# A change to a kernel

A Trainium2 kernel in raw Bass. Each change is traced through the code before it is run; then its result is given, and at the end why.

## The inputs

The reference program's inputs, by name, type and shape:

~~~text
x: float32 [32, 32, 512]
ctx_1024: float32 [32, 257, 512]
mask_BxS2_bf0: bool [32, 257]
L0_xattn_Wq: float32 [512, 1024]
L0_xattn_bq: float32 [1024]
L0_xattn_Wk: float32 [512, 1024]
L0_xattn_bk: float32 [1024]
L0_xattn_Wv: float32 [512, 1024]
L0_xattn_bv: float32 [1024]
L0_xattn_Wo: float32 [1024, 512]
L0_xattn_bo: float32 [512]
L0_attn_w_qkv: float32 [3072, 512]
L0_attn_w_gate: float32 [1024, 512]
L0_attn_w_out: float32 [512, 1024]
L0_ffn_gate_w: float32 [64, 512]
L0_ffn_w_gate: float32 [64, 384, 512]
L0_ffn_w_up: float32 [64, 384, 512]
L0_ffn_w_down: float32 [64, 512, 384]
L1_xattn_Wq: float32 [1024, 512]
L1_xattn_bq: float32 [1024]
L1_xattn_Wk: float32 [1024, 512]
L1_xattn_bk: float32 [1024]
L1_xattn_Wv: float32 [1024, 512]
L1_xattn_bv: float32 [1024]
L1_xattn_Wo: float32 [512, 1024]
L1_xattn_bo: float32 [512]
L1_attn_Wq: float32 [512, 512]
L1_attn_Wk: float32 [512, 512]
L1_attn_Wv: float32 [512, 512]
L1_attn_Wo: float32 [512, 512]
L1_ffn_W_experts: float32 [8, 512, 512]
L1_ffn_b_experts: float32 [8, 512]
L1_ffn_W_router: float32 [8, 512]
L1_ffn_b_router: float32 [8]
~~~

## The kernel

This version passes the check below. Parts that the changes do not touch are left out, as marked.

~~~python
from contextlib import ExitStack, contextmanager
import concourse.bass as bass
from concourse import mybir
F32 = mybir.dt.float32
BF16 = mybir.dt.bfloat16
I32 = mybir.dt.int32
U32 = mybir.dt.uint32
U8 = mybir.dt.uint8
ALU = mybir.AluOpType
ACT = mybir.ActivationFunctionType
AX = mybir.AxisListType
P = 128
B, S, D = 32, 32, 512
TILES = B * S // P
SEQS = P // S
KD = D // P
NCTX = 257
TAIL = NCTX - S
H = 16
DH = 64
HD = H * DH
BANK = 512
EXPERTS, TOPK, CAP, INTER = 64, 8, 128, 384
EXPERTS1, TOPK1 = 8, 2
SLOTS = 4
ROUND = 8
# ... lines 27 to 33 left out
class Count:
    def __init__(self):
        self.n, self.i, self.per = 0, None, 0
    def add(self, k=1):
        self.n += k
    def value(self, back=0):
        n = self.n - back
        return n if self.i is None else self.i * self.per + n
@contextmanager
def rounds(eng, n, per):
    starts = [c.n for c, _ in per]
    with eng.Fori(0, n) as i:
        for c, k in per:
            c.i, c.per = i, k
        yield i
    for (c, k), start in zip(per, starts):
        assert c.n == start + k, (c.n - start, k)
        c.i, c.per, c.n = None, 0, start + k * n
def wait(eng, sem, value):
    if not isinstance(value, int) or value > 0:
        eng.wait_ge(sem, value)
class Counts:
# ... lines 56 to 64 stand in the diff
        self.cross, self.gated, self.rope = cross, gated, rope
        self.width = H * dh
        self.halves = self.width // BANK
        self.chunks = self.width // P
        self.parts = 3 - self.halves
# ... lines 70 to 75 left out
        self.per_proj = self.parts + len(self.early) + len(self.late) + 1
        self.per_tp = 4 + 2 * self.halves + 2
def build(nc, t):
    with ExitStack() as ctx:
        def sb(name, words, dt=F32):
            return ctx.enter_context(nc.sbuf_tensor(name, [P, words], dt))[:, :]
        def sem(name):
            return ctx.enter_context(nc.semaphore(name))
        def carve(buf, base, *sizes):
            for n in sizes:
                assert base + n <= buf.shape[1], (base, n)
                yield buf[:, base:base + n]
                base += n
        x = sb("x", TILES * D)
        arena = sb("arena", 33280)
        work = sb("work", 14464)
        small = sb("small", 1240)
        ident = sb("ident", P)
        psum = ctx.enter_context(nc.psum_tensor("psum", [P, 8 * BANK], F32))[:, :]
        bank = [psum[:, n * BANK:(n + 1) * BANK] for n in range(8)]
        PROJ, SCORE, TP = 0, 2, 6
        W = KD * HD
# ... lines 98 to 101 left out
        wk1, wv1, qp, ut = carve(arena, 0, W, W, KD * H * P, KD * H * P)
        wo1, wq1, bo1 = carve(arena, 24576, W, W, D)
# ... lines 104 to 107 left out
        xn, xnT = carve(work, 0, D, D)
        (ctxh, q, k, v, gate, qT, kT, s, pT, tail0, tail1, rest) = carve(
            work, 2 * D, D, HD, HD, HD, HD, HD, HD, H * P, H * P, KD * TAIL, KD * TAIL, D)
# ... lines 111 to 114 left out
        (logit, prob, sel, ranked, chosen, wsel, wrest, eq, selb, cumb, posm, slotinfo, iota128,
         onehot0, onehot1, xg0, xg1, xgT0, xgT1, gtanh, hid0, hid1, y0, y1,
         stats_all, mv_all, var_all, half_all, root_all, step_all) = carve(
            work, 2 * D, EXPERTS, EXPERTS, EXPERTS, TOPK, TOPK, EXPERTS, EXPERTS, TOPK * EXPERTS,
            EXPERTS // 2, EXPERTS // 2, TILES * EXPERTS, TILES * EXPERTS * INFO // 2, CAP,
            TILES * CAP // 2, TILES * CAP // 2, D, D, D, D, INTER, INTER, INTER, D, D,
            6 * TILES, 2 * TILES, TILES, TILES, TILES, TILES)
        chosen_u = chosen.bitcast(U32)
# ... lines 123 to 133 stand in the diff
            at[0] += n
            assert at[0] <= 1240, at
            return small[:, at[0] - n:at[0]]
        stats, mv, var, half, root, step = some(6), some(2), some(1), some(1), some(1), some(1)
        negmax, total, inv, restp = some(H), some(H), some(H), some(H)
        blockmask, causal, apart = some(P), some(P), some(P)
        keymask = some(TILES * S)
        keymask_u8 = some(TILES * S // 4)
        csum = some(KD * SEQS)
        top, rsum, rinv = some(1), some(1), some(1)
# ... lines 144 to 154 stand in the diff
                                         "k1", "v1", "q1", "o1", "ctx_last", "bias_q1", "bias1", "bo1", "rope", "alibi", "aq1", "ak1", "av1", "ao1",
                                         "tables1", "experts1")}
        s_ctxh, s_tail_used = sem("ctx_head_loaded"), sem("ctx_tail_summed")
        s_tail = [sem("ctx_tail_even_loaded"), sem("ctx_tail_odd_loaded")]
        s_rest = sem("ctx_rest_ready")
        s_ready = sem("small_tables_ready")
        s_xn = sem("xn_ready")
# ... lines 162 to 167 stand in the diff
        s_out = sem("stored")
        s_xn_d, s_x_d, s_x_back = sem("xn_rows_written"), sem("x_rows_written"), [sem("x_tile0_back"), sem("x_back")]
        s_logit, s_exp, s_sel = sem("logits_ready"), sem("routing_exp_ready"), sem("choice_ready")
        s_ew = [sem(f"expert_weights_{j}") for j in range(SLOTS)]
        s_onehot, s_idx, s_slot = sem("onehot_ready"), sem("slots_full"), sem("slots_ready")
        s_gather = [sem("gathered_even"), sem("gathered_odd")]
        s_xgt, s_xgt_free = sem("slots_turned"), sem("slots_turned_taken")
        s_g, s_gu, s_gtanh, s_h = sem("gate_full"), sem("up_full"), sem("expert_tanh_ready"), sem("hidden_ready")
        s_y, s_y_ready = sem("down_full"), sem("down_ready")
# ... lines 177 to 183 stand in the diff
        attn0 = Attention("attn0", DH, {"q": "qkv0", "gate": "gate0", "out": "out0"}, gated=True)
        attn1 = Attention("attn1", D // H, {"q": "aq1", "k": "ak1", "v": "av1", "out": "ao1"}, rope=True)
        weights = {(attn1, "q"): awq1, (attn1, "k"): awk1, (attn1, "v"): awv1, (attn1, "out"): awo1, (xattn0, "q"): wq0, (xattn0, "k"): wk0, (xattn0, "v"): wv0, (xattn0, "rest"): wv0,
                   (xattn0, "out"): wo0, (attn0, "gate"): wgate0, (attn0, "out"): wout0}
        for n, which in enumerate("qkv"):
            weights[attn0, which] = wqkv0[:, n * W:(n + 1) * W]
        def moving(st, which, half_):
# ... lines 191 to 202 stand in the diff
            for j, src in enumerate(pieces):
                done = nc.tensor.transpose(to[:, j * P:(j + 1) * P], src, ident[:, :])
            done.then_inc(s_tp, 1)
            c.tp.add()
        def pe_turn_xn(pe, c, parts, banks=2):
            c.xn.add()
            wait(pe, s_xn, c.xn.value())
            n = KD // parts
            for part in range(parts):
                def emit(to):
                    for j in range(n):
                        at = (part * n + j) * P
                        done = nc.tensor.transpose(to[:, j * P:(j + 1) * P], xn[:, at:at + P], ident[:, :])
                    return done
                pe_project(pe, c, emit, banks)
        def attention_pe(pe, st, c):
            def projections(blocks, first=False):
                for which, half_ in blocks:
# ... lines 221 to 234 left out
                    def emit(to):
                        for j in range(KD):
                            done = nc.tensor.matmul(to, src[:, j * P:(j + 1) * P], w[:, j, :],
                                                    start=(j == 0), stop=(j == KD - 1))
                        return done
                    pe_project(pe, c, emit)
            def turn_probs():
                for g in st.order:
                    c.p.add()
                    wait(pe, s_p, c.p.value())
                    pe_transpose(pe, c, [s[:, (4 * g + j) * P:(4 * g + j + 1) * P] for j in range(4)])
            def first_half(first=False):
# ... lines 247 to 249 left out
                wait(pe, s_proj_free, c.proj.value())
                projections(st.early, first)
            def turn_qk():
                wait(pe, s_proj_free, c.proj.value(len(st.late)))
# ... lines 254 to 257 left out
            def scores(turned):
                wait(pe, s_tp_free, turned)
                for h in range(H):
                    ch, off = divmod(h * st.dh, P)
# ... lines 262 to 267 left out
            def values():
                for m, g in enumerate(st.order):
                    wait(pe, s_tp_free, c.tp.value(3 - m))
                    for n in range(4 * g, 4 * g + 4):
                        at = st.places[n] * st.dh
# ... lines 273 to 275 left out
            def turn_out():
                c.o.add()
                wait(pe, s_o_ready, c.o.value())
                n = st.chunks // 2
                for part in range(2):
                    pe_transpose(pe, c, [o[:, (part * n + j) * P:(part * n + j + 1) * P] for j in range(n)])
            def project_out():
                wait(pe, s_tp_free, c.tp.value())
                w = weights[st, "out"].rearrange("p (k n) -> p k n", k=st.chunks)
                def emit(to):
                    for j in range(st.chunks):
                        done = nc.tensor.matmul(to, oT[:, j * P:(j + 1) * P], w[:, j, :],
                                                start=(j == 0), stop=(j == st.chunks - 1))
                    return done
                pe_project(pe, c, emit)
            first_half(True)
            wait(pe, s_proj_free, c.proj.value(1))
# ... lines 293 to 298 left out
            with rounds(pe, TILES - 1, counts):
# ... lines 300 to 302 left out
                turned = turn_qk()
# ... lines 304 to 310 left out
        def route_pe(pe, c):
            def tile():
                pe_turn_xn(pe, c, 2)
                wait(pe, s_proj_free, c.proj.value())
# ... lines 315 to 324 left out
                wait(pe, s_sel, c.sel.value())
# ... lines 326 to 330 left out
        def experts_pe(pe, c):
            def slots_of(e, r):
# ... lines 333 to 335 left out
                for j in range(TILES):
                    at = ROUND * r + e
# ... lines 338 to 350 left out
            def gate_up(e, r):
                wait(pe, s_ew[e % SLOTS], 32 * r + 16 * (e // SLOTS) + 16)
                wait(pe, s_xgt_free, ROUND * r + e + 1)
                for m in range(2):
                    w = slots[e % SLOTS][:, m * KD * INTER:(m + 1) * KD * INTER]
                    to = bank[e % 2 * 2 + m]
                    for n in range(INTER // P):
                        for j in range(KD):
                            at = j * INTER + n * P
# ... lines 360 to 386 left out
        def cross_pe(pe, c):
            qpv = qp.rearrange("p (c b n) -> p c b n", c=KD, b=SEQS)
            utv = ut.rearrange("p (c h n) -> p c h n", c=KD, h=H)
            def project_q(behind):
                wait(pe, s_proj_free, c.proj.value(behind))
                w = wq1.rearrange("p (k n) -> p k n", k=KD)
                for half_ in range(2):
                    def emit(to):
                        for j in range(KD):
                            done = nc.tensor.matmul(to, xnT[:, j * P:(j + 1) * P], w[:, j, half_ * BANK:(half_ + 1) * BANK],
                                                    start=(j == 0), stop=(j == KD - 1))
                        return done
                    pe_project(pe, c, emit)
            def turn_q():
                for half_ in range(2):
# ... lines 402 to 427 stand in the diff
                for rt in range(4):
                    for j in range(KD):
                        done = nc.tensor.matmul(bank[SCORE + rt][:, 0:NCTX], qpv[:, j, b, rt * P:(rt + 1) * P],
                                                ctxT[b % 2][:, j * NCTX:(j + 1) * NCTX], start=(j == 0), stop=(j == KD - 1))
                    done.then_inc(s_s, 1)
# ... lines 433 to 444 stand in the diff
                            at = kc * D + j * P
                            done = nc.tensor.matmul(to, ctxr[b % 2][:, at:at + P], pT1[:, kc * 4 * P:(kc + 1) * 4 * P],
                                                    start=(kc == 0), stop=(kc == 1))
                        return done
                    pe_project(pe, c, emit)
# ... lines 450 to 471 stand in the diff
                pe_project(pe, c, emit)
# ... lines 473 to 495 stand in the diff
            pe_turn_xn(pe, c, 1)
# ... lines 497 to 508 stand in the diff
        def moe1_pe(pe, c):
            pe.wait_ge(s_w["experts1"], 16 * EXPERTS1)
            pe.wait_ge(s_w["tables1"], 16 * TABLES1)
            wait(pe, s_proj_free, c.proj.value())
            def tile():
                pe_turn_xn(pe, c, 2, 4)
                wait(pe, s_proj_free, c.proj.value())
                def product(w, n):
                    def emit(to):
                        for j in range(KD):
                            done = nc.tensor.matmul(to[:, 0:n], xnT[:, j * P:(j + 1) * P], w[:, j * n:(j + 1) * n],
                                                    start=(j == 0), stop=(j == KD - 1))
                        return done
# ... lines 522 to 526 left out
                wait(pe, s_wmat, c.wmat.value())
                pe_transpose(pe, c, [wmat])
                wait(pe, s_tp_free, c.tp.value())
# ... lines 530 to 551 left out
        def layernorm(dve, i):
# ... lines 553 to 561 left out
            nc.vector.tensor_scalar(xn, xt, mv[:, 0:1], root, ALU.subtract, ALU.mult).then_inc(s_xn, 1)
# ... lines 563 to 573 left out
        def dve_take(dve, c, op, banks=2):
            c.proj.add()
            wait(dve, s_proj, c.proj.value())
            op(bank[PROJ + (c.proj.n - 1) % banks]).then_inc(s_proj_free, 1)
# ... lines 578 to 586 left out
        def attention_dve(dve, st, c):
            def take(blocks, then=lambda n: None):
                for n, (which, half_) in enumerate(blocks):
                    part = slice(half_ * BANK, (half_ + 1) * BANK)
                    def op(src):
                        if which in "qk" and st.rope:
                            to, at = {"q": (q, 0), "k": (k, 2 * D)}[which]
                            cos, sin = rope[:, at:at + D], rope[:, at + D:at + 2 * D]
                            swapped = gate[:, 0:D] if which == "q" else gate[:, D:2 * D]
                            turned = swapped.rearrange("p (n two) -> p n two", two=2)
                            pairs, sins = (a.rearrange("p (n two) -> p n two", two=2) for a in (src, sin))
                            nc.vector.tensor_tensor(to[:, part], src, cos, ALU.mult)
                            for n in range(2):
                                nc.vector.tensor_tensor(turned[:, :, n], pairs[:, :, 1 - n], sins[:, :, n], ALU.mult)
                            dve.drain()
                            return nc.vector.tensor_tensor(to[:, part], to[:, part], swapped, ALU.add)
                        if which == "q":
                            if st.cross:
                                return nc.vector.scalar_tensor_tensor(q[:, part], src, st.dh ** -0.5, bq0[:, part],
                                                                      ALU.mult, ALU.add)
                            return nc.vector.tensor_scalar(q[:, part], src, st.dh ** -0.5, None, ALU.mult)
                        if which == "gate":
                            return nc.vector.tensor_copy(gate[:, part], src)
                        if which == "rest":
                            return nc.vector.scalar_tensor_tensor(vrest[:, part], bv0[:, part], float(TAIL), src,
                                                                  ALU.mult, ALU.add)
                        to = {"k": k, "v": v}[which]
                        if st.cross:
                            return nc.vector.tensor_tensor(to[:, part], src, {"k": bk0, "v": bv0}[which][:, part], ALU.add)
                        return nc.vector.tensor_copy(to[:, part], src)
# ... lines 617 to 621 left out
            def sum_tail(b):
# ... lines 623 to 626 left out
                if b == SEQS - 1:
                    dve.drain()
                    nc.vector.tensor_copy(rest.rearrange("p (c n) -> p c n", n=S),
                                          csum.unsqueeze(2).broadcast_to([P, KD * SEQS, S])).then_inc(s_rest, 1)
            def take_early():
                take(st.early, sum_tail if st.cross else lambda n: None)
            def mask_scores(i):
# ... lines 634 to 639 left out
                for m, g in enumerate(st.order):
                    c.s.add()
                    wait(dve, s_s, c.s.value())
                    part = s[:, 4 * g * P:4 * (g + 1) * P].rearrange("p (h n) -> p h n", h=4)
# ... lines 644 to 727 left out
        def route_dve(dve, c):
            def normalise(i):
                xt = x[:, bass.ds(i * D, D)]
                wait(dve, s_xn_d, i * 16)
                nc.vector.tensor_scalar(xn, xt, mv_all[:, bass.ds(i * 2, 1)], root_all[:, bass.ds(i, 1)],
                                        ALU.subtract, ALU.mult).then_inc(s_xn, 1)
            def choose(i, meanwhile=lambda: None):
# ... lines 735 to 740 left out
                wait(dve, s_exp, c.route.value())
# ... lines 742 to 759 left out
                nc.vector.tensor_copy(selb, sel).then_inc(s_sel, 1)
# ... lines 761 to 783 left out
        def experts_dve(dve, c):
            posv = posm.rearrange("p (t e) -> p t e", t=TILES)
            def ask(e, r):
                wait(dve, s_idx, ROUND * r + e - 1)
                at = ROUND * r + e
# ... lines 789 to 792 left out
                nc.vector.tensor_tensor(onehot[e % 2].rearrange("p (t n) -> p t n", t=TILES),
                                        iota128.unsqueeze(1).broadcast_to([P, TILES, CAP]),
                                        place.broadcast_to([P, TILES, CAP]), ALU.is_equal).then_inc(s_onehot, 1)
# ... lines 796 to 810 left out
            def silu_up(e, r):
# ... lines 812 to 815 left out
                nc.vector.scalar_tensor_tensor(hid[e % 2], gtanh, 0.5, bank[e % 2 * 2 + 1][:, 0:INTER],
                                               ALU.mult, ALU.mult).then_inc(s_h, 1)
            def take_down(e, r):
                wait(dve, s_scatter, 128 * r + 16 * (e - 2) + 16)
                wait(dve, s_y, ROUND * r + e + 1)
                nc.vector.tensor_scalar(y[e % 2], bank[5 + e % 2], wslot[:, e % ROUND:e % ROUND + 1], None,
                                        ALU.mult).then_inc(s_y_ready, 1)
# ... lines 823 to 837 left out
        def cross_dve(dve, c):
            qpv = qp.rearrange("p (c b h n) -> p c b h n", c=KD, b=SEQS, h=H)
            utv = ut.rearrange("p (c h b n) -> p c h b n", c=KD, h=H, b=SEQS)
            def take_q():
                for half_ in range(2):
                    part = slice(half_ * BANK, (half_ + 1) * BANK)
                    dve_take(dve, c, lambda src: nc.vector.scalar_tensor_tensor(
                        q1[:, part], src, DH ** -0.5, bq1[:, part], ALU.mult, ALU.add))
            def keys_bias():
                dve.drain()
                nc.vector.tensor_tensor(qk, q1, bk1, ALU.mult)
                dve.drain()
                nc.vector.tensor_reduce(ctok, qk.rearrange("p (h n) -> p h n", h=H), AX.X, ALU.add)
                dve.drain()
                for b in range(SEQS):
# ... lines 853 to 859 stand in the diff
                for rt in range(4):
                    c.s.add()
                    wait(dve, s_s, c.s.value())
                    nc.vector.tensor_reduce(negmax[:, rt:rt + 1], bank[SCORE + rt][:, 0:NCTX], AX.X, ALU.max, negate=True)
                dve.drain()
                cb = crow[:, b * 4:b * 4 + 4]
# ... lines 866 to 905 stand in the diff
                dve.drain()
# ... lines 907 to 929 stand in the diff
            layernorm(dve, 0)
            dve.wait_ge(s_w["bias_q1"], 16)
            nc.vector.tensor_scalar(bq1, bq1, DH ** -0.5, None, ALU.mult)
            dve.drain()
# ... lines 934 to 949 stand in the diff
            nc.vector.tensor_copy(step, step).then_inc(s_end["xattn1"], 1)
        def moe1_dve(dve, c):
            dve.wait_ge(s_w["tables1"], 16 * TABLES1)
            nc.vector.memset(wmat, 0.0)
            dve.drain()
            def tile(i):
# ... lines 956 to 961 left out
                wait(dve, s_exp, c.route.value())
# ... lines 963 to 988 left out
        def act_take(act, c, to):
            c.tp.add()
            wait(act, s_tp, c.tp.value())
            src = bank[TP + (c.tp.n - 1) % 2]
            nc.scalar.copy(to, src[:, 0:to.free_size()]).then_inc(s_tp_free, 1)
        def attention_act(act, st, c):
# ... lines 995 to 998 left out
            def exps():
                if st.gated:
                    c.gate.add()
                    wait(act, s_gate, c.gate.value())
                    nc.scalar.activation(gate, gate, ACT.Tanh, scale=0.5).then_inc(s_gate_tanh, 1)
                for m, g in enumerate(st.order):
                    c.sm.add()
                    wait(act, s_sm, c.sm.value())
                    if m == 3 and st.cross:
                        nc.scalar.activation(restp, restp, ACT.Exp)
                    for n in range(4 * g, 4 * g + 4):
                        part = s[:, n * P:(n + 1) * P]
                        done = nc.scalar.activation(part, part, ACT.Exp, bias=negmax[:, n:n + 1],
                                                    accum_out=total[:, n:n + 1])
                    done.then_inc(s_p, 1)
# ... lines 1014 to 1032 left out
        def route_act(act, c):
            with rounds(act, TILES, [(c.route, 1)]) as i:
                act.wait_ge(s_xn, i + 2 * TILES + 1)
                act.dma_start(xn_d[bass.ds(i * P, P), :], xn).then_inc(s_xn_d, 16)
                c.route.add()
                wait(act, s_logit, c.route.value())
                nc.scalar.activation(prob, logit, ACT.Exp, bias=top, accum_out=rsum).then_inc(s_exp, 1)
        def experts_act(act, c):
            def turned(e, r):
                wait(act, s_xgt, ROUND * r + e + 1)
                nc.scalar.copy(xgT[e % 2], bank[4]).then_inc(s_xgt_free, 1)
            def tanh(e, r):
                wait(act, s_h, ROUND * r + e)
                wait(act, s_g, ROUND * r + e + 1)
                nc.scalar.activation(gtanh, bank[e % 2 * 2][:, 0:INTER], ACT.Tanh, scale=0.5).then_inc(s_gtanh, 1)
# ... lines 1048 to 1050 left out
            def eight(r, final):
                for e in range(ROUND):
                    if not (final and e >= ROUND - 1):
                        tanh(e + 1, r)
                    if not (final and e >= ROUND - 2):
                        turned(e + 2, r)
            with act.Fori(0, EXPERTS // ROUND - 1) as r:
# ... lines 1058 to 1085 stand in the diff
            def tile():
                c.route.add()
                wait(act, s_logit, c.route.value())
                nc.scalar.activation(prob1, logit1, ACT.Exp, bias=top, accum_out=rsum).then_inc(s_exp, 1)
# ... lines 1090 to 1128 left out
        def _(pool):
# ... lines 1130 to 1132 left out
            pool.wait_ge(s_end["attn0"], 1)
# ... lines 1134 to 1153 left out
            def scatter(e, r):
# ... lines 1155 to 1157 left out
                pool.indirect_dma_start(x_d, bass.IndirectOffsetOnAxis(
                    ap=sidx.bitcast(U32)[:, e % ROUND:e % ROUND + 1], axis=0), y[e % 2], None,
                    bounds_check=B * S - 1, oob_is_err=False, compute_op=ALU.add).then_inc(s_scatter, 16)
# ... lines 1161 to 1174 left out
        def _(sp):
# ... lines 1176 to 1178 left out
            def load_row(to, name, s_):
                sp.dma_start(to, t[name].partition_broadcast(P)).then_inc(s_, 16)
            def load_head(i):
                sp.dma_start(ctxh, t["ctx_head"][bass.ds(i * P, P), :]).then_inc(s_ctxh, 16)
            def load_tail(b, i):
                sp.dma_start(tail[b % 2], t["ctx_tail"][bass.ds((i * SEQS + b) * P, P), :]).then_inc(s_tail[b % 2], 16)
# ... lines 1185 to 1198 left out
            sp.dma_start(keymask_u8.bitcast(U8), t["mask"]).then_inc(s_const, 16)
# ... lines 1200 to 1206 left out
            def load_tile(i, projected):
                for b in range(SEQS):
                    if b == 2:
                        sp.wait_ge(s_proj, projected)
                        load_head(i)
                    sp.wait_ge(s_tail_used, i * SEQS + b - 1)
# ... lines 1213 to 1217 left out
            sp.wait_ge(s_proj, TILES * xattn0.per_proj - len(xattn0.late) - 1)
            load(wgate0, "gate0", KD, s_w["gate0"])
            load(wout0, "out0", HD // P, s_w["out0"])
            sp.wait_ge(s_end["xattn0"], 1)
# ... lines 1222 to 1224 left out
            for j in range(SLOTS):
                if j == 2:
                    sp.wait_ge(s_end["attn0"], 1)
                sp.dma_start(slots[j], t["experts0"][j * P:(j + 1) * P, :]).then_inc(s_ew[j], 16)
            with sp.Fori(1, EXPERTS // SLOTS) as r:
                for j in range(SLOTS):
                    sp.wait_ge(s_y, r * 4 - 3 + j)
                    sp.dma_start(slots[j], t["experts0"][bass.ds((r * SLOTS + j) * P, P), :]).then_inc(s_ew[j], 16)
            sp.wait_ge(s_scatter, 16 * EXPERTS)
# ... lines 1234 to 1249 stand in the diff
                if isinstance(i, int) and b < 2:
                    load_columns(b, i * SEQS + b)
                    load_rows(b, i * SEQS + b)
                    return
                sp.wait_ge(s_s, (i * SEQS + b - 1) * 4 + before_s)
                load_columns(b, i * SEQS + b)
                sp.wait_ge(s_proj, i * CROSS_TILE + before + mixed[b - 2] if b >= 2
                           else (i - 1) * CROSS_TILE + before + mixed[b + 2])
                load_rows(b, i * SEQS + b)
            load_ctx(0, 0)
            load_ctx(1, 0)
            sp.dma_start(x[:, D:].rearrange("p (t d) -> p t d", t=TILES - 1),
# ... lines 1262 to 1281 stand in the diff
            sp.dma_start(alibi, t["alibi"]).then_inc(s_w["alibi"], 16)
            sp.wait_ge(s_end["xattn1"], 1)
            load(awv1, "av1", KD, s_w["av1"])
# ... lines 1285 to 1292 left out
            with sp.Fori(0, TILES) as i:
                sp.wait_ge(s_final, i + 1)
                sp.dma_start(t["out"][bass.ds(i * P, P), :], x[:, bass.ds(i * D, D)]).then_inc(s_out, 16)
            sp.wait_ge(s_out, 16 * TILES)
def kernel(**inputs):
# ... lines 1298 to 1305 left out
    ctxT = ctx.reshape(B, NCTX, KD, P).transpose(0, 3, 2, 1)
# ... lines 1307 to 1312 left out
    arrays = {
# ... lines 1314 to 1316 left out
        "mask": np.repeat(a["mask_BxS2_bf0"][:, :S].reshape(TILES, SEQS, S).transpose(1, 0, 2),
                          S, axis=0).reshape(P, TILES * S),
# ... lines 1319 to 1336 left out
    arrays.update({
# ... lines 1338 to 1340 left out
        "iota128": np.tile(np.arange(CAP, dtype=np.float32), (P, 1)),
        "tokens": np.stack([np.stack([token, np.full(P, j), np.ones(P)], -1) for j in range(TILES)], 1)
        .reshape(P, TILES * 3).astype(np.float32),
# ... lines 1344 to 1350 stand in the diff
        "ao1": transposed(a["L1_attn_Wo"]),
        "rope": np.concatenate([cos * scale, sin * scale, cos, sin], axis=1).astype(np.float32),
        "alibi": alibi.reshape(P, H * P).astype(np.float32),
# ... lines 1354 to 1365 left out
~~~

## The check

Each version is built for the chip and then run in the instruction-level simulator with its race detector on. The run must end, and the outputs must be finite and agree with the reference within bounds. A version can fail by a data race, a semaphore race, a deadlock, NaN or inf, wrong values, a read of memory that it has not written, or a refusal by the build. The simulator fills memory that was never written with NaN and refuses most reads of bytes that still belong to an earlier tile. The race detector takes semaphore waits and drains, with what follows from them, as order. Queue order serves between TensorE's matmuls and transposes, except in the row-tile case below; on another engine it does not order a compute instruction's write after an earlier compute instruction's read, whatever the distance. It also counts as data races, when nothing orders them, two engines on one PSUM bank and 32-partition quadrant, reads included; two matmuls from different row tiles of one tiling mode into one bank and quadrant; and two Pool instructions in which different Q7 cores both read or both write the same 16 partitions, the cores being counted from each operand's start partition. A wait on an engine's compute instruction covers its earlier compute instructions. Most reads of SBUF or PSUM bytes last written under another tensor's name are refused, padding included.

## Change 1, to the kernel above

~~~diff
--- before.py
+++ after.py
@@ -56,9 +56,9 @@
     def __init__(self):
         self.xn, self.proj, self.tp, self.p, self.sm = Count(), Count(), Count(), Count(), Count()
         self.s, self.o, self.rest, self.ctxh = Count(), Count(), Count(), Count()
-        self.gate, self.sel, self.wmat, self.route = Count(), Count(), Count(), Count()
+        self.e, self.gate, self.sel, self.wmat, self.route = Count(), Count(), Count(), Count(), Count()
         self.tail = [Count(), Count()]
-        self.ctxT, self.ctxr, self.vlast = [Count(), Count()], [Count(), Count()], Count()
+        self.ctxT, self.ctxr = [Count(), Count()], [Count(), Count()]
 class Attention:
     def __init__(self, name, dh, loads, cross=False, gated=False, rope=False):
         self.name, self.dh, self.loads = name, dh, loads
@@ -123,11 +123,10 @@
         selb, cumb, slotinfo, tri, ones = (b.bitcast(BF16) for b in (selb, cumb, slotinfo, tri, ones))
         onehot, xg, xgT = [onehot0.bitcast(BF16), onehot1.bitcast(BF16)], [xg0, xg1], [xgT0, xgT1]
         hid, y = [hid0, hid1], [y0, y1]
-        (q1, qT1, o1, p1, pT1, ctxT0, ctxr0, ctxT1, ctxr1, vlast, bq1, bk1, bv1) = carve(
-            work, 2 * D, HD, HD, HD, SEQS * NCTX, 2 * SEQS * P, *[KD * NCTX, 2 * D] * 2, HD, HD, HD, HD)
-        ctxT, ctxr = [ctxT0, ctxT1], [ctxr0, ctxr1]
-        oT1, qk = qT1, o1
-        ctx_last = p1[:, 0:KD * B]
+        (q1, qT1, qk, p1, pT1, ctxT0, ctxr0, ctxT1, ctxr1, plast0, plast1, ctx_last, bq1, bk1, bv1) = carve(
+            work, 2 * D, HD, HD, HD, SEQS * NCTX, 2 * SEQS * P, *[KD * NCTX, 2 * D] * 2, H * S, H * S, KD * B, HD, HD, HD // P)
+        ctxT, ctxr, plast = [ctxT0, ctxT1], [ctxr0, ctxr1], [plast0, plast1]
+        oT1 = qT1
         router1, wmat, wT, bexp, brouter, iota8, logit1, prob1, pick, ranked1, chosen1 = carve(
             work, 2 * D, KD * EXPERTS1, P, P, D, *[EXPERTS1] * 7)
         def some(n, at=[0]):
@@ -144,11 +143,9 @@
         gidx, sidx, wslot = carve(keymask_u8, 2 * H, ROUND, ROUND, ROUND)
         fidx, empty, zero, held = some(1), some(1), some(1), some(1)
         ctok, crow, negc = some(H), some(H), some(SEQS)
-        ends = restp[:, 0:2 * SEQS]
-        tok_ends = keymask_u8[:, 0:2 * H]
+        sums = restp[:, 0:SEQS]
         xn_d = nc.dram_tensor("xn_rows", (B * S, D), F32, kind="Internal").ap()
         x_d = nc.dram_tensor("x_rows", (B * S, D), F32, kind="Internal").ap()
-        vlast_d = nc.dram_tensor("last_values", (B, HD), F32, kind="Internal").ap()
         s_x0, s_x = sem("x_tile0_loaded"), sem("x_loaded")
         s_ident, s_const = sem("identity_loaded"), sem("constants_loaded")
         s_w = {n: sem("loaded_" + n) for n in ("q0", "k0", "v0", "o0", "bias_qk0", "bias_vo0", "qkv0", "gate0", "out0", "tables0", "iota128",
@@ -162,6 +159,7 @@
         s_proj, s_proj_free = sem("projection_full"), sem("projection_taken")
         s_tp, s_tp_free = sem("transposed_full"), sem("transposed_taken")
         s_s, s_sm, s_p = sem("scores_full"), sem("scores_masked"), sem("probs_ready")
+        s_e = sem("exponentials_ready")
         s_o, s_o_ready = sem("output_full"), sem("output_ready")
         s_gate, s_gate_tanh = sem("gate_ready"), sem("gate_tanh_ready")
         s_end = {n: sem("finished_" + n) for n in ("xattn0", "attn0", "moe0", "xattn1", "attn1")}
@@ -177,7 +175,6 @@
         s_scatter = sem("scattered")
         s_ctxT = [sem("ctx_columns_even"), sem("ctx_columns_odd")]
         s_ctxr = [sem("ctx_rows_even"), sem("ctx_rows_odd")]
-        s_vlast_d, s_vlast = sem("last_values_written"), sem("last_values_loaded")
         s_held = sem("held")
         s_wmat, s_final = sem("expert_shares_ready"), sem("tile_final")
         xattn0 = Attention("xattn0", DH, {"q": "q0", "k": "k0", "v": "v0", "out": "o0"}, cross=True)
@@ -191,12 +188,17 @@
             w = weights[st, which].rearrange("p (k n) -> p k n", k=KD)
             return w[:, :, half_ * BANK:(half_ + 1) * BANK]
         block = ctx.enter_context(nc.Block())
-        ROUTE_PROJ, CROSS_PROJ = 4, 3 + H
-        CROSS_TILE = CROSS_PROJ + SEQS * 4 + 3
+        ROUTE_PROJ, CROSS_PROJ = 4, 3 + H // 2
+        CROSS_TILE = CROSS_PROJ + SEQS * KD + 3
+        CROSS_TP = 3 * SEQS + 2 + H // 2
         def pe_project(pe, c, emit, banks=2):
             wait(pe, s_proj_free, c.proj.value(banks - 1))
             emit(bank[PROJ + c.proj.n % banks]).then_inc(s_proj, 1)
             c.proj.add()
+        def pe_project_act(pe, c, emit):
+            wait(pe, s_tp_free, c.tp.value(1))
+            emit(bank[TP + c.tp.n % 2]).then_inc(s_tp, 1)
+            c.tp.add()
         def pe_transpose(pe, c, pieces):
             wait(pe, s_tp_free, c.tp.value(1))
             to = bank[TP + c.tp.n % 2]
@@ -402,26 +404,21 @@
                     wait(pe, s_proj_free, c.proj.value(1 - half_))
                     pe_transpose(pe, c, [q1[:, (half_ * 4 + j) * P:(half_ * 4 + j + 1) * P] for j in range(4)])
             def queries_wk():
-                for h in range(H):
-                    if h % 8 == 0:
-                        wait(pe, s_tp_free, c.tp.value(1 - h // 8))
-                    pair, off = h // 2, h % 2 * DH
-                    def emit(to):
-                        for j in range(KD):
-                            at = pair * D + j * P
+                turned = c.tp.value(1), c.tp.value()
+                for pair in range(H // 2):
+                    if pair % 4 == 0:
+                        wait(pe, s_tp_free, turned[pair // 4])
+                    wait(pe, s_proj_free, c.proj.value(1))
+                    wait(pe, s_tp_free, c.tp.value(1))
+                    for j in range(KD):
+                        at = pair * D + j * P
+                        for off, to in ((0, bank[PROJ + c.proj.n % 2]), (DH, bank[TP + c.tp.n % 2])):
                             done = nc.tensor.matmul(to[:, j * P:(j + 1) * P], wk1[off:off + DH, at:at + P],
                                                     qT1[off:off + DH, pair * P:(pair + 1) * P], start=True, stop=True)
-                        return done
-                    pe_project(pe, c, emit)
-            def last_values():
-                w = wv1.rearrange("p (k n) -> p k n", k=KD)
-                for half_ in range(2):
-                    def emit(to):
-                        for j in range(KD):
-                            done = nc.tensor.matmul(to[0:B, :], ctx_last[:, j * B:(j + 1) * B],
-                                                    w[:, j, half_ * BANK:(half_ + 1) * BANK], start=(j == 0), stop=(j == KD - 1))
-                        return done
-                    pe_project(pe, c, emit)
+                            if j == KD - 1:
+                                done.then_inc(s_tp if off else s_proj, 1)
+                    c.proj.add()
+                    c.tp.add()
             def scores(b):
                 c.ctxT[b % 2].add(16)
                 wait(pe, s_ctxT[b % 2], c.ctxT[b % 2].value())
@@ -433,12 +430,13 @@
             def turn_weights():
                 c.p.add(4)
                 wait(pe, s_p, c.p.value())
+                pe_transpose(pe, c, [p1[:, (rt + 1) * NCTX - 1:(rt + 1) * NCTX].broadcast_to([P, P]) for rt in range(4)])
                 for kc in range(2):
                     pe_transpose(pe, c, [p1[:, rt * NCTX + kc * P:rt * NCTX + (kc + 1) * P] for rt in range(4)])
-            def mix(b):
+            def mix(b, turned):
                 c.ctxr[b % 2].add(16)
                 wait(pe, s_ctxr[b % 2], c.ctxr[b % 2].value())
-                wait(pe, s_tp_free, c.tp.value())
+                wait(pe, s_tp_free, turned)
                 for j in range(KD):
                     def emit(to):
                         for kc in range(2):
@@ -450,22 +448,22 @@
             def out_heads(half_):
                 w = wv1.rearrange("p (k n) -> p k n", k=KD)
                 def emit(to):
-                    for h in range(half_ * 8, half_ * 8 + 8):
+                    for pair in range(half_ * 4, half_ * 4 + 4):
                         for j in range(KD):
-                            done = nc.tensor.matmul(to[:, h % 8 * DH:(h % 8 + 1) * DH], utv[:, j, h, :],
-                                                    w[:, j, h * DH:(h + 1) * DH], start=(j == 0), stop=(j == KD - 1))
+                            for r in range(2):
+                                h = pair * 2 + r
+                                done = nc.tensor.matmul(to[r * DH:(r + 1) * DH, pair % 4 * P:(pair % 4 + 1) * P],
+                                                        w[:, j, h * DH:(h + 1) * DH], utv[:, j, h, :],
+                                                        start=(j == 0), stop=(j == KD - 1))
                     return done
                 pe_project(pe, c, emit)
-            def turn_out():
-                for half_ in range(2):
-                    wait(pe, s_proj_free, c.proj.value(1 - half_))
-                    pe_transpose(pe, c, [o1[:, (half_ * 4 + j) * P:(half_ * 4 + j + 1) * P] for j in range(4)])
             def project_out():
                 w = wo1.rearrange("p (k n) -> p k n", k=HD // P)
+                halves = c.proj.value(1), c.proj.value()
                 def emit(to):
                     for j in range(HD // P):
                         if j % 4 == 0:
-                            wait(pe, s_tp_free, c.tp.value(1 - j // 4))
+                            wait(pe, s_proj_free, halves[j // 4])
                         done = nc.tensor.matmul(to, oT1[:, j * P:(j + 1) * P], w[:, j, :],
                                                 start=(j == 0), stop=(j == HD // P - 1))
                     return done
@@ -473,23 +471,26 @@
             def tile(final):
                 for b in range(SEQS - 1):
                     turn_weights()
+                    turned = c.tp.value()
                     scores(b + 1)
-                    mix(b)
+                    mix(b, turned)
                 turn_weights()
+                turned = c.tp.value()
                 if not final:
                     pe_turn_xn(pe, c, 1)
-                mix(SEQS - 1)
+                mix(SEQS - 1, turned)
+                mixed = c.proj.value()
                 if not final:
                     project_q(KD)
                     turn_q()
                     queries_wk()
-                wait(pe, s_proj_free, c.proj.value(0 if final else 2 + H))
+                wait(pe, s_proj_free, mixed)
                 out_heads(0)
                 if not final:
                     wait(pe, s_proj_free, c.proj.value(1))
+                    wait(pe, s_tp_free, c.tp.value())
                     scores(0)
                 out_heads(1)
-                turn_out()
                 project_out()
             for name in ("q1", "k1", "v1"):
                 pe.wait_ge(s_w[name], 16)
@@ -497,12 +498,11 @@
             project_q(0)
             turn_q()
             queries_wk()
-            pe.wait_ge(s_w["ctx_last"], 16)
-            last_values()
-            wait(pe, s_proj_free, c.proj.value(2))
+            wait(pe, s_proj_free, c.proj.value())
+            wait(pe, s_tp_free, c.tp.value())
             scores(0)
             pe.wait_ge(s_w["o1"], 16)
-            with rounds(pe, TILES - 1, [(c.xn, 1), (c.proj, CROSS_TILE), (c.tp, 4 + 2 * SEQS), (c.p, 4 * SEQS),
+            with rounds(pe, TILES - 1, [(c.xn, 1), (c.proj, CROSS_TILE), (c.tp, CROSS_TP), (c.p, 4 * SEQS),
                                         *[(n, 16 * SEQS // 2) for n in c.ctxT + c.ctxr]]):
                 tile(False)
             tile(True)
@@ -853,7 +853,7 @@
                     for n in range(4):
                         nc.vector.tensor_copy(crow[n * S:(n + 1) * S, b * 4:b * 4 + 4], ctok[b * S:(b + 1) * S, n::4])
             def take_queries():
-                for h in range(H):
+                for h in range(0, H, 2):
                     dve_take(dve, c, lambda src: nc.vector.tensor_copy(
                         qpv[:, :, :, h, :], src.rearrange("p (c b n) -> p c b n", c=KD, b=SEQS)))
             def maxima(b):
@@ -866,40 +866,26 @@
                 nc.vector.tensor_tensor(negc, negmax[:, 0:4], cb, ALU.subtract)
                 dve.drain()
                 nc.vector.tensor_tensor(negc, negc, cb, ALU.add).then_inc(s_sm, 1)
-            def move_ends(b):
+            def normalise():
+                c.e.add(4)
                 c.p.add(4)
-                wait(dve, s_p, c.p.value())
-                nc.vector.tensor_copy(ends[:, SEQS:], p1.rearrange("p (r n) -> p r n", r=4)[:, :, NCTX - 1])
-                dve.drain()
-                for n in range(4):
-                    nc.vector.tensor_copy(tok_ends[b * S:(b + 1) * S, n * 8:n * 8 + 8], ends[n * S:(n + 1) * S, :])
-            def take_mix(b):
-                for j in range(KD):
-                    dve_take(dve, c, lambda src: nc.vector.tensor_copy(
-                        utv[:, j, :, b, :], src.rearrange("p (h n) -> p h n", h=H)))
-            def last_share():
-                sums, last = (tok_ends.rearrange("p (n k r) -> p k r n", n=4, k=2)[:, k] for k in range(2))
-                dve.drain()
-                nc.vector.reciprocal(inv.rearrange("p (r n) -> p r n", r=4), sums)
-                dve.drain()
-                nc.vector.tensor_tensor(negmax.rearrange("p (r n) -> p r n", r=4), last,
-                                        inv.rearrange("p (r n) -> p r n", r=4), ALU.mult)
-                dve.drain()
-                c.vlast.add(16)
-                wait(dve, s_vlast, c.vlast.value())
-                vl = vlast.rearrange("p (h n) -> p h n", h=H)
-                nc.vector.tensor_tensor(vl, vl, negmax.unsqueeze(2).broadcast_to([P, H, DH]), ALU.mult)
-                dve.drain()
-                nc.vector.tensor_tensor(vlast, vlast, bv1, ALU.add)
+                wait(dve, s_e, c.e.value())
+                nc.vector.reciprocal(inv[:, 0:4], sums)
+                dve.drain()
+                for rt in range(4):
+                    part = p1[:, rt * NCTX:(rt + 1) * NCTX]
+                    nc.vector.tensor_scalar(part, part, inv[:, rt:rt + 1], None, ALU.mult).then_inc(s_p, 1)
+            def take_mix(b, i, chunks):
+                for j in chunks:
+                    last = ctx_last[:, bass.ds(i * SEQS + j * B + b, 1)]
+                    dve_take(dve, c, lambda src: nc.vector.scalar_tensor_tensor(
+                        utv[:, j, :, b, :], plast[b % 2].rearrange("p (h n) -> p h n", h=H), last,
+                        src.rearrange("p (h n) -> p h n", h=H), ALU.mult, ALU.add))
             def take_heads(half_):
                 part = slice(half_ * BANK, (half_ + 1) * BANK)
-                weight = inv[:, half_ * 8:half_ * 8 + 8].unsqueeze(2).broadcast_to([P, 8, DH])
-                def op(src):
-                    nc.vector.tensor_tensor(o1[:, part].rearrange("p (h n) -> p h n", h=8),
-                                            src.rearrange("p (h n) -> p h n", h=8), weight, ALU.mult)
-                    dve.drain()
-                    return nc.vector.tensor_tensor(o1[:, part], o1[:, part], vlast[:, part], ALU.add)
-                dve_take(dve, c, op)
+                dve_take(dve, c, lambda src: nc.vector.tensor_tensor(
+                    oT1[:, part].rearrange("p (n c) -> p n c", n=4), src.rearrange("p (n c) -> p n c", n=4),
+                    bv1[:, 4 * half_:4 * half_ + 4].unsqueeze(2).broadcast_to([P, 4, P]), ALU.add))
             def add_to_x(i):
                 xt = x[:, bass.ds(i * D, D)]
                 dve_take(dve, c, lambda src: nc.vector.tensor_tensor(xt, xt, src, ALU.add))
@@ -907,23 +893,23 @@
                 nc.vector.tensor_tensor(xt, xt, bo1, ALU.add)
             def tile(i, final):
                 for b in range(SEQS - 1):
-                    move_ends(b)
                     maxima(b + 1)
-                    take_mix(b)
-                move_ends(SEQS - 1)
+                    take_mix(b, i, (0, 1))
+                    normalise()
+                    take_mix(b, i, (2, 3))
                 if not final:
                     dve_take_xn(dve, c, 1)
-                take_mix(SEQS - 1)
+                take_mix(SEQS - 1, i, range(KD))
                 if not final:
                     take_q()
                     take_queries()
                     keys_bias()
-                last_share()
                 take_heads(0)
                 if not final:
                     maxima(0)
                 take_heads(1)
                 if not final:
+                    normalise()
                     layernorm(dve, (i + 2) % TILES)
                 add_to_x(i)
             dve.wait_ge(s_x_back[0], 16)
@@ -934,16 +920,15 @@
             dve_take_xn(dve, c, 1)
             take_q()
             take_queries()
-            for half_ in range(2):
-                part = slice(half_ * BANK, (half_ + 1) * BANK)
-                dve_take(dve, c, lambda src: nc.vector.tensor_copy(vlast[0:B, part], src[0:B, :]))
             dve.wait_ge(s_w["bias1"], 16 * 2)
             keys_bias()
+            maxima(0)
+            normalise()
             dve.wait_ge(s_x_back[1], 16)
             layernorm(dve, 1)
             dve.wait_ge(s_w["bo1"], 16)
-            maxima(0)
-            with rounds(dve, TILES - 1, [(c.proj, CROSS_TILE), (c.s, 4 * SEQS), (c.p, 4 * SEQS), (c.vlast, 16)]) as i:
+            dve.wait_ge(s_w["ctx_last"], 16)
+            with rounds(dve, TILES - 1, [(c.proj, CROSS_TILE), (c.s, 4 * SEQS), (c.e, 4 * SEQS), (c.p, 4 * SEQS)]) as i:
                 tile(i, False)
             tile(TILES - 1, True)
             dve.drain()
@@ -1058,28 +1043,36 @@
                 eight(r, False)
             eight(EXPERTS // ROUND - 1, True)
         def cross_act(act, c):
+            qpv = qp.rearrange("p (c b h n) -> p c b h n", c=KD, b=SEQS, h=H)
             def turned(to):
                 for half_ in range(2):
                     act_take(act, c, to[:, half_ * BANK:(half_ + 1) * BANK])
+            def take_queries():
+                for h in range(1, H, 2):
+                    c.tp.add()
+                    wait(act, s_tp, c.tp.value())
+                    src = bank[TP + (c.tp.n - 1) % 2]
+                    nc.scalar.copy(qpv[:, :, :, h, :], src.rearrange("p (c b n) -> p c b n", c=KD, b=SEQS)).then_inc(s_tp_free, 1)
             def exps():
                 c.sm.add()
                 wait(act, s_sm, c.sm.value())
                 for rt in range(4):
                     nc.scalar.activation(p1[:, rt * NCTX:(rt + 1) * NCTX], bank[SCORE + rt][:, 0:NCTX], ACT.Exp,
-                                         bias=negc[:, rt:rt + 1], accum_out=ends[:, rt:rt + 1]).then_inc(s_p, 1)
+                                         bias=negc[:, rt:rt + 1], accum_out=sums[:, rt:rt + 1]).then_inc(s_e, 1)
             def tile(final):
-                for b in range(SEQS - 1):
+                for b in range(SEQS):
+                    act_take(act, c, plast[b % 2])
                     turned(pT1)
-                    exps()
-                turned(pT1)
+                    if b < SEQS - 1:
+                        exps()
                 if not final:
                     turned(qT1)
-                if not final:
+                    take_queries()
                     exps()
-                turned(oT1)
             turned(qT1)
+            take_queries()
             exps()
-            with rounds(act, TILES - 1, [(c.tp, 4 + 2 * SEQS), (c.sm, SEQS)]):
+            with rounds(act, TILES - 1, [(c.tp, CROSS_TP), (c.sm, SEQS)]):
                 tile(False)
             tile(True)
         def moe1_act(act, c):
@@ -1234,16 +1227,14 @@
             sp.dma_start(x[:, 0:D], x_d[0:P, :]).then_inc(s_x_back[0], 16)
             load_row(bq1, "bq1", s_w["bias_q1"])
             sp.dma_start(ctx_last, t["ctx_last"]).then_inc(s_w["ctx_last"], 16)
-            for to, name in ((bk1, "bk1"), (bv1, "bv1")):
-                load_row(to, name, s_w["bias1"])
+            load_row(bk1, "bk1", s_w["bias1"])
+            sp.dma_start(bv1, t["bv1"]).then_inc(s_w["bias1"], 16)
             def load_columns(b, seq):
                 sp.dma_start(ctxT[b % 2], t["ctxT"][bass.ds(seq * P, P), :]).then_inc(s_ctxT[b % 2], 16)
             def load_rows(b, seq):
                 sp.dma_start(ctxr[b % 2].rearrange("p (c d) -> p c d", c=2),
                              t["ctx"][bass.ds(seq, 1), 0:2 * P, :].rearrange("o (c p) d -> (o p) c d", p=P)).then_inc(s_ctxr[b % 2], 16)
-            def load_last(i):
-                sp.dma_start(vlast, vlast_d[bass.ds(i * SEQS, SEQS), :].unsqueeze(1).broadcast_to([SEQS, S, HD])).then_inc(s_vlast, 16)
-            before = TILES * (xattn0.per_proj + attn0.per_proj + ROUTE_PROJ) + CROSS_PROJ + 2
+            before = TILES * (xattn0.per_proj + attn0.per_proj + ROUTE_PROJ) + CROSS_PROJ
             mixed = [KD, 2 * KD, 3 * KD, 4 * KD + 1]
             before_s = TILES * 4 * 2
             def load_ctx(b, i):
@@ -1262,20 +1253,14 @@
                          x_d[P:, :].rearrange("(t p) d -> p t d", p=P)).then_inc(s_x_back[1], 16)
             load(wo1, "o1", HD // P, s_w["o1"])
             load_row(bo1, "bo1", s_w["bo1"])
-            sp.wait_ge(s_proj_free, before)
-            sp.dma_start(vlast_d, vlast[0:B, :]).then_inc(s_vlast_d, 16)
-            sp.wait_ge(s_vlast_d, 16)
-            load_last(0)
             load_ctx(2, 0)
             load_ctx(3, 0)
             with sp.Fori(1, TILES) as i:
                 load_ctx(0, i)
                 load_ctx(1, i)
-                sp.wait_ge(s_proj_free, i * CROSS_TILE + before - 1)
-                load_last(i)
                 load_ctx(2, i)
                 load_ctx(3, i)
-            sp.wait_ge(s_proj, before + (TILES - 1) * CROSS_TILE - 3)
+            sp.wait_ge(s_proj, before + (TILES - 1) * CROSS_TILE - 2)
             load(awq1, "aq1", KD, s_w["aq1"])
             load(awk1, "ak1", KD, s_w["ak1"])
             sp.dma_start(rope, t["rope"]).then_inc(s_w["rope"], 16)
@@ -1344,7 +1329,7 @@
         "tri": (token[:, None] < token[None, :]).astype(bf16), "ones": np.ones((P, P), bf16),
         "q1": transposed(a["L1_xattn_Wq"]), "k1": a["L1_xattn_Wk"], "v1": transposed(a["L1_xattn_Wv"]),
         "o1": transposed(a["L1_xattn_Wo"]),
-        "bq1": a["L1_xattn_bq"], "bk1": a["L1_xattn_bk"], "bv1": a["L1_xattn_bv"], "bo1": a["L1_xattn_bo"],
+        "bq1": a["L1_xattn_bq"], "bk1": a["L1_xattn_bk"], "bv1": a["L1_xattn_bv"].reshape(HD // P, P).T, "bo1": a["L1_xattn_bo"],
         "ctx_last": ctxT[:, :, :, -1].transpose(1, 2, 0).reshape(P, KD * B),
         "ctx": ctx, "ctxT": ctxT.reshape(B * P, KD * NCTX),
         "aq1": transposed(a["L1_attn_Wq"]), "ak1": transposed(a["L1_attn_Wk"]), "av1": transposed(a["L1_attn_Wv"]),
~~~

### Trace

1. The diff in order.
- Counts: `e` added, `vlast` dropped.
- Carve of `work`: `o1` and `vlast` go; `qk`, `plast0`, `plast1` and a separate `ctx_last` come; `bv1` shrinks to 8 words.
- `sums = restp[:, 0:SEQS]` replaces `ends` and `tok_ends`; `vlast_d` is dropped.
- Semaphores: `s_e` added, two `vlast` ones removed.
- `CROSS_PROJ` = 11, `CROSS_TILE` = 30, `CROSS_TP` = 22; `pe_project_act` is defined.
- PE: `queries_wk` uses a PROJ and a TP bank per pair; `last_values` and `turn_out` go; `turn_weights` gains a broadcast transpose; `mix` takes `turned`; `out_heads` emits transposed output.
- DVE: even heads only; `normalise`, a fused `take_mix`, `take_heads` into `oT1`.
- ACT: odd heads, `plast` copies, `s_e`.
- SP: `bv1` load, no `vlast` traffic, `before` and the final wait altered.
- Host: `bv1` becomes [128, 8].

2. Carve. There are 15 names and 15 sizes. Start 1024; +3072 = 4096; +1028 = 5124; +1024 = 6148; +4104 = 10252; +1024 = 11276; +128 = 11404; +2048 = 13452; +8 = 13460 words, under 14464. The old end was 14348, so the new layout reaches no word beyond the old one.

3. Projection counts. The PE prologue emits 1 turn, 2 queries halves and 8 pairs, which is 11 = `3 + H // 2`. A non-final tile emits 16 mixes, 1, 2, 8, 2 heads and 1 output = 30. DVE takes 16 + 1 + 2 + 8 + 2 + 1 = 30. The final tile has 19 on both sides. `before` loses the 2 of `last_values`, matching.

4. TP counts. PE per tile: 4·3 transposes, 2 of `turn_q`, 8 odd-head results = 22. ACT per tile: 4·(1 + 2), 2, 8 = 22; prologue 10 on each side, final 12 on each. The orders agree: `act_take(act, c, plast[b % 2])`, two `pT1` halves, then `qT1`, then the odd heads.

5. The other `rounds` counts. `normalise` runs once in the prologue, then three times plus once per non-final tile: 16 for `e` and for `p`. `maxima` likewise gives 16 for `s` and 4 for `sm`. The final tile has three of each. Total 32 groups, and PE's `turn_weights` asks for 32.

6. Could `tile` deadlock? First trip: `normalise(0)` precedes the loop, so `turn_weights` starts. PE then issues `scores(1)` before `mix(0, turned)`. DVE needs scores first in `maxima(1)`, which raises `s_sm`; then it takes mix chunks 0 and 1. ACT finishes `plast` and `pT1` and runs `exps`; `normalise(1)` waits only for that. DVE then takes chunks 2 and 3. PE's two-bank limit needs only chunks already being taken. At the tile's end `out_heads(0)`, then `scores(0)`, then `out_heads(1)` match `take_heads(0)`, `maxima(0)`, `take_heads(1)`. No cycle appears.

7. Does `queries_wk` let two row tiles meet in one bank? Offset 0 goes to `bank[PROJ + c.proj.n % 2]`, offset 64 to `bank[TP + c.tp.n % 2]`. PROJ is banks 0 and 1, TP 6 and 7, so they are never shared. Each bank is released first by `c.proj.value(1)` and `c.tp.value(1)`. The Trainium skill's PSUM page restricts different row tiles within one bank only. `turned` is captured after both `qT1` transposes, so pairs 0 to 3 need half 0 and pairs 4 to 7 half 1. Correct.

8. Is all of `qp` written before `scores(0)`? In the prologue PE waits on `c.proj.value()` and `c.tp.value()`. In a tile it waits `c.proj.value(1)`, which leaves only `out_heads(0)` outstanding, and `c.tp.value()`. Even heads from DVE and odd from ACT are both covered. The old readers, `scores(3)`, precede the query matmuls on PE, whose increments both writers await.

9. `p1`, `sums` and `inv`. ACT overwrites `p1` in `exps(b+1)` after taking all three transposes of `b`, and after `s_sm`, which covers DVE's earlier in-place scaling and its read of `sums`. DVE rewrites `negc` in `maxima(b+1)` after `normalise(b)` waited `s_e`. DVE rewriting `inv` needs a wait or a drain after the earlier reads; `maxima` holds `dve.drain()` between two calls of `normalise`.

10. `plast` reuse. At `b = 2` ACT writes `plast[0]` after transposes that waited for `normalise(2)`; on DVE that stands after all of `take_mix(0)`. At the next tile's `b = 0`, `normalise(0)` stands after `take_mix(2)` and `take_mix(3)`. Is the read after the write? `mix` waits `s_tp_free` for `turned`, covering the plast copy, and DVE waits for mix's `s_proj`.

11. Values of the last token. Transposing a column broadcast over 128 gives every partition the row of weights; four `rt` blocks of (4 heads, 32 rows) form `(h n)`. `ctx_last` is `(P, KD, B)`, indexed `i * SEQS + j * B + b`: tile 7, j = 3, b = 3 gives 28 + 96 + 3 = 127, the last of 128. `scalar_tensor_tensor` takes one PSUM tensor, which is legal for VectorE. DVE waits `s_w["ctx_last"]` before the rounds.

12. `out_heads`. The `r` groups interleave over `j` in one bank, so could one `start` clear the other's bits? Head r = 0 writes partitions 0–63 and r = 1 writes 64–127. The Trainium skill's PSUM page clears per bank and written 32-partition quadrants, and calls groups in different quadrants of one bank independent. Pairs follow one another in separate columns, each stopped before the next starts. The result is row `r * 64 + dh` of chunk `pair`, as `wo1` expects; host `bv1` gives `bv[n * 128 + p]`, matching.

13. `oT1 = qT1`. DVE writes it after out_heads' `s_proj`, later on PE than the query matmuls reading `qT1`. `project_out` waits `halves[j // 4]`. ACT's next `qT1` write waits on transposes behind `project_out`.

14. SP. Final wait: `-2` is `out_heads(0)` of tile 6. With `-3`, the last offset-64 matmul of the queries, issued after the PROJ one, would not be covered; `-2` covers it. `mixed` still gives mix ends 4, 8, 12 and 17. `bias1` reaches 32 from two loads. The destinations of `awq1` and `rope` are left out.

15. Forecast. No fault was found. The riskiest new access is the two-engine filling of `qp` through split banks, closed by `wait(pe, s_tp_free, c.tp.value())` before `scores(0)`. What remains is the zero-step transpose operand's acceptance by the builder, on which the Trainium skill does not say, and the unseen handling of a transposed host array. A pass is expected.

Verdict before the run: it passes the check (chance of passing: 82 in 100).

### Result

The version passed the check. It also gave the right result on a Trainium2 chip.

## Why change 1 passed

A near version failed with a data race:

~~~text
RaceCondition: Single-core race (core 0)
READ(small) without proper synchronization with prior op WRITE(small) which is Activation instruction #1051, but this READ is only synchronized with Activation instructions through #1050.
Prior Instruction I-6469 : ACT Activation wait:S[scores_masked]>=R[Activation_tmp_6466] out=[dt.float32@work_set+7680:[[14464, 128], [1, 128]], dt.float32@small_set+28:[[1240, 128], [1, 1]]] in=[dt.float32@work_set+7680:[[14464, 128], [1, 128]], dt.float32@small_set+12:[[1240, 128], [1, 1]], 1, 0] func=ActivationFunctionType.Exp 
[cut]
~~~

From that version to this one:

~~~diff
--- before.py
+++ after.py
@@ -869,4 +869,5 @@
             def normalise():
                 c.e.add(4)
+                c.p.add(4)
                 wait(dve, s_e, c.e.value())
                 nc.vector.reciprocal(inv[:, 0:4], sums)
@@ -928,5 +929,5 @@
             dve.wait_ge(s_w["bo1"], 16)
             dve.wait_ge(s_w["ctx_last"], 16)
-            with rounds(dve, TILES - 1, [(c.proj, CROSS_TILE), (c.s, 4 * SEQS), (c.e, 4 * SEQS)]) as i:
+            with rounds(dve, TILES - 1, [(c.proj, CROSS_TILE), (c.s, 4 * SEQS), (c.e, 4 * SEQS), (c.p, 4 * SEQS)]) as i:
                 tile(i, False)
             tile(TILES - 1, True)
~~~

The place most easily broken is a count that DVE no longer waits on here. The change moves the increments of `s_p` to DVE: `normalise` scales `p1` with `.then_inc(s_p, 1)`, and ACT's `exps` raises `s_e` instead. In `normalise` DVE waits only on `s_e`, and nowhere in this phase on `s_p`, so its own `c.p` looks useless here.

Yet `s_p` keeps rising by 4 per call over 1 + 7·4 + 3 = 32 calls, 128 in all, and `attention_act` later raises the same semaphore after its exponentials. The line `c.p.add(4)` in `normalise`, with `(c.p, 4 * SEQS)` in `rounds`, keeps DVE's expected value level with it.

The near version lacks both. Its message names an ACT `Exp` writing `small_set+28`. By the carve order that is `total[:, 0]`, with `negmax` at 12 as bias and `s` at `work_set+7680`, so the pair lies in `exps` of an attention phase. The reader is likely DVE taking `total` behind an `s_p` wait 128 too low, already met; those DVE lines are left out. In the kernel before the change, `move_ends` held `c.p.add(4)`.

The deciding rule, from the code, is that, where a shared semaphore is not cleared or lowered in between, the count of each engine that waits on it must include every increment before the awaited one, if the wait is to cover that one.

The trace in hindsight. The forecast was right. Step 5 came closest to the deciding point: 16 for `e` and for `p` per non-final tile, and 32 groups in all, both of which recount. It did not say what DVE's `c.p` is for, since DVE never waits on `s_p` in this phase, so the carry into the later attention was not closed. Step 14 left the destinations of `awq1` and `rope` open because their lines are left out. The run settles the doubts of step 15: the build took the broadcast transpose operand, and the transposed `bv1` array gave right values, also on the chip.

To carry over. When a semaphore's increments move to another engine and a wait on it is dropped, check that every engine which waits on it in a later phase still counts the increments made here.
